# A change to a kernel

A Trainium2 kernel in raw Bass. Each change is traced through the code before it is run; then its result is given, and at the end why.

## The inputs

The reference program's inputs, by name, type and shape:

~~~text
L0_attn_x: float32 [4, 1024, 128]
L0_attn_Wq: float32 [128, 128]
L0_attn_Wk: float32 [128, 128]
L0_attn_Wv: float32 [128, 128]
L0_attn_Wo: float32 [128, 128]
L0_attn_W_down_kv: float32 [128, 32]
L0_attn_W_up_k: float32 [32, 128]
L0_attn_W_up_v: float32 [32, 128]
L0_ffn_w_router: float32 [128, 8]
L0_ffn_fc1_w: float32 [8, 128, 256]
L0_ffn_fc2_w: float32 [8, 128, 128]
L0_ffn_gate_w: float32 [128, 256]
L0_ffn_up_w: float32 [128, 256]
L0_ffn_down_w: float32 [256, 128]
~~~

## The kernel

This version passes the check below. Parts that the changes do not touch are left out, as marked.

~~~python
from contextlib import ExitStack
import numpy as np
import concourse.bass as bass
from concourse import mybir
F32 = mybir.dt.float32
BF16 = mybir.dt.bfloat16
I32 = mybir.dt.int32
U32 = mybir.dt.uint32
ALU = mybir.AluOpType
ACT = mybir.ActivationFunctionType
AX_X = mybir.AxisListType.X
P = 128
HEADS = 16
HD = 8
CLAMP = 10000.0
DECAY_RATE = 0.01 * 0.01
# ... lines 17 to 19 left out
NPART = 3
TERMS = NPART * NPART * HD
def shape_constants(S, D):
    pos = np.arange(S, dtype=np.float64) - S // 2
    rows = np.stack([np.exp(-DECAY_RATE * pos), np.exp(DECAY_RATE * pos)]).astype(np.float32)
# ... lines 25 to 31 stand in the diff
    band = np.exp(-DECAY_RATE * np.abs(c - j - (S - P))).astype(np.float32)
    return rows, pack, band
def block_kernel(nc, x, Wq, Wk, Wv, Wo, Wd, Wuk, Wuv, Wr, fc1, fc2, gate_w, up_w, down_w,
                 decay_rows, const_pack, decay_band, out):
    B, S, D = x.shape
    L = Wd.shape[1]
    E, _, F2 = fc1.shape
    F = F2 // 2
    NT = S // P
    HALF = S // 2
    CT = HALF // P
    PAIRS = B * HEADS // 2
    PPB = HEADS // 2
    NCH = B * 2
    NE = E + gate_w.shape[1] // F
    SCALE = float(np.float32(1.0) / (np.sqrt(np.float32(D)) + np.float32(1e-8)))
    NORM_LIMIT = (SCORE_LIMIT / SCALE) ** 2
    assert D == P and HEADS * HD == P and F == P and S == 1024 and PPB == NT and NE == E + 2
# ... lines 50 to 52 left out
    parts_dram = nc.dram_tensor("parts_dram", (2, NPART, B * P, 2 * S), BF16, kind="Internal").ap()
    raw_dram = nc.dram_tensor("raw_dram", (2, B * P, S), F32, kind="Internal").ap()
    with ExitStack() as ctx:
        def sb(name, shape, dt=F32):
            return ctx.enter_context(nc.sbuf_tensor(name, shape, dt))
        def sem(name):
            return ctx.enter_context(nc.semaphore(name))
        xT = sb("xT", [P, B * S])
        attn_pair = xT[:, :].rearrange("t (p g c d) -> t p g c d", p=PAIRS, g=4, c=CT)
        attn_chunk = xT[:, :].rearrange("t (b x h c d) -> t b h c x d", b=B, x=HEADS, h=2, c=CT)
        qT = sb("qT", [P, B * S])
        kT = sb("kT", [P, B * S])
        qkT = (qT, kT)
        V_all = sb("V_all", [P, PAIRS, NT, 2 * HD])
        stacks = sb("stacks", [P, 3 * 2 * 2 * 2 * S], BF16)
        sv = stacks[:, :].rearrange("r (u k h v s) -> r u k h v s", u=3, k=2, h=2, v=2)
        probs = sb("probs", [P, 6, S])
        stage = sb("stage", [P, 2, NPART, 2 * S], BF16)
        ptmp = sb("ptmp", [P, 2, S])
        rows_sb = sb("rows_sb", [P, 2, S])
        cpk = sb("cpk", [P, const_pack.shape[1]])
        Vring = sb("Vring", [P, 3, NT, 2, 32])
# ... lines 75 to 85 stand in the diff
        test = sb("test", [P, 8])
        testv = sb("testv", [P, 3 * NCH])
        flag = sb("flag", [1, 1], I32)
        Wo_sb = sb("Wo_sb", [P, D])
        Wr_sb = sb("Wr_sb", [P, E])
        late = stage[:, :, :, :].rearrange("p k a s -> p (k a s)").bitcast(F32)
        up_sb = late[:, 0:NE * 2 * F].rearrange("p (e n) -> p e n", e=NE)
        dn_sb = late[:, NE * 2 * F:NE * (2 * F + D)].rearrange("p (e n) -> p e n", e=NE)
        small = sb("small", [P, 512])
        ident = cpk[:, 0:P]
        diag_fix = cpk[:, P:2 * P]
        head_sum = cpk[:, 2 * P:2 * P + 32]
        lane8 = cpk[:, 2 * P + 32:2 * P + 64]
        ones = cpk[:, 2 * P + 64:2 * P + 65]
        x_tok = probs[:, 0:B, :]
        gflat = stacks[:, :].bitcast(F32)
        g_qk = gflat[0:HD, 0:4 * S].rearrange("d (k h s) -> d k h s", k=2, h=2)
        g_band = gflat[:, 4 * S:4 * S + 2 * S - P]
        g_q = gflat[0:HD, 6 * S:6 * S + P]
        g_scores, g_probs, g_pT = probs[:, 0, :], probs[:, 1, :], probs[:, 2, :]
# ... lines 106 to 112 stand in the diff
        ps = ctx.enter_context(nc.psum_tensor("ps", [P, 8, HALF], F32))
        bank = [ps[:, n, :] for n in range(8)]
# ... lines 115 to 126 stand in the diff
        pool_stored = [sem("pool_stored_q"), sem("pool_stored_k")]
        pairs_stored = sem("pairs_stored")
        stack_loaded = [sem(f"stack_loaded{u}") for u in range(3)]
        scores_ready, diag_done = sem("scores_ready"), sem("diag_done")
        score_slots_free, prob_slots_free, exp_done = sem("score_slots_free"), sem("prob_slots_free"), sem("exp_done")
        v_copied, o_evacuated, o_turned, rec_done, o_kept = (sem(n) for n in ("v_copied", "o_evacuated", "o_turned", "rec_done", "o_kept"))
        g_raw, g_loaded, g_band_in, g_dve, g_pe, g_act = (sem(n) for n in ("g_raw", "g_loaded", "g_band_in", "g_dve", "g_pe", "g_act"))
        apart_ticks = sem("apart_ticks")
        attn_done = sem("attn_done")
        c_x = [sem("chunk_x0"), sem("chunk_x1")]
        c_a, c_aT, c_aTk, c_wo, c_y = (sem(n) for n in ("a_gathered", "a_turned", "a_kept", "wo_ready", "y_done"))
        c_lgk, pool_const, ln_chain, ln2_chain, route_chain = (sem(n) for n in ("logits_kept", "pool_const", "ln_chain", "ln2_chain", "route_chain"))
        c_var, c_rstd, c_xn, c_xnT, c_xnTk, c_lg = (sem(n) for n in ("var_done", "rstd_done", "xn_done", "xn_turned", "xn_kept", "logits_ready"))
        c_gap, c_exp, c_w = sem("gap_done"), sem("gap_exp"), sem("route_done")
        e_up, e_silu, e_hid, e_dn, e_part, e_acc = (sem(n) for n in ("up_ready", "silu_done", "hidden_done", "down_ready", "part_done", "acc_done"))
        c_shared, c_var2, c_rstd2, c_out = sem("shared_done"), sem("var2_done"), sem("rstd2_done"), sem("out_done")
        c_store = [sem("stored0"), sem("stored1")]
        block = ctx.enter_context(nc.Block())
        BODY_PAIRS = 3
        TPP = 2 * NT
        TPB = BODY_PAIRS * TPP
# ... lines 148 to 154 stand in the diff
            eng.sem_inc(apart_ticks, 1)
        class Chain:
            def __init__(self, eng, s, per_call):
                self.eng, self.s, self.per_call = eng, s, per_call
            def start(self, call, offset=0):
                self.base, self.k = call * self.per_call + offset, 0
            def link(self, ins, wait=True):
                self.k += 1
                ins.then_inc(self.s, 1)
                if wait:
                    self.eng.wait_ge(self.s, self.base + self.k)
# ... lines 166 to 181 left out
        def _(sp):
            sp.dma_start(cpk[:, :], const_pack).then_inc(s_pack, 16)
# ... lines 184 to 188 left out
            sp.dma_start(Wq_sb[:, :], Wq).then_inc(s_wq, 16)
            for b in range(B):
                sp.dma_start(x_tok[:, b, :].rearrange("p (t d) -> p t d", t=NT), x_tiles[b]).then_inc(s_x[b], 16)
            for v in range(2):
                sp.dma_start(rows_sb[:, v, :], decay_rows[v:v + 1, :].to_broadcast([P, S])).then_inc(s_rows, 16)
# ... lines 194 to 216 stand in the diff
                        apart(sp)
                        sp.wait_ge(pairs_stored, i * 3 + (u + 1))
                        load_pair(i * 3 + u, u)
                for p in range(TAIL, PAIRS):
# ... lines 221 to 227 stand in the diff
                    sp.dma_start(raw_dram[n].rearrange("(b r) s -> r b s", b=B),
                                 qkT[n][:, :].rearrange("r (b s) -> r b s", b=B)).then_inc(g_raw, 16)
                sp.wait_ge(g_raw, 32)
                with sp.Fori(0, PAIRS) as p:
# ... lines 232 to 245 stand in the diff
                sp.dma_start(x_res[q].rearrange("p (t d) -> p t d", t=CT),
                             x_rows[bass.ds(c * HALF, HALF), :].rearrange("(t p) d -> p t d", p=P)).then_inc(c_x[q], 16)
            def chunk_store(c, q):
                sp.wait_ge(c_out, c + 1)
                sp.dma_start(out_rows[bass.ds(c * HALF, HALF), :].rearrange("(t p) d -> p t d", p=P),
                             outb[q].rearrange("p (t d) -> p t d", t=CT)).then_inc(c_store[q], 16)
            for q in range(2):
                sp.sem_inc(c_store[q], 16)
            chunk_io(0, 0, True)
            chunk_io(1, 1, True)
            with sp.Fori(0, NCH // 2 - 1) as i:
                for q in range(2):
                    chunk_io(i * 2 + (q + 2), q, False)
                    chunk_store(i * 2 + q, q)
            for q in range(2):
                chunk_store(NCH - 2 + q, q)
            for q in range(2):
# ... lines 263 to 299 stand in the diff
            def gather(c, b, q):
                if b is not None:
                    pool.wait_ge(c_xnTk, c)
                nc.gpsimd.tensor_copy(a_chunk[q].rearrange("t (o c h d) -> t o c h d", o=1, c=CT, h=HEADS),
                                      attn_chunk[:, bass.ds(0 if b is None else b, 1), q, :, :, :]).then_inc(c_a, 1)
# ... lines 305 to 313 stand in the diff
                    pool.wait_ge(e_part, c * E + (e + 1))
                    if e:
                        pool.wait_ge(e_acc, c * E + e)
# ... lines 317 to 337 stand in the diff
                    nc.scalar.activation(xT[:, b * S + h * HALF:b * S + (h + 1) * HALF], bank[h], ACT.Copy).then_inc(xT_copied, 1)
                for h in range(2):
                    if b:
                        act.wait_ge(norm_ready, 2 * b + h - 1)
                    for n in range(2):
                        act.wait_ge(qk_ready, 4 * b + 2 * h + n + 1)
                        src = bank[2 + 2 * h + n]
                        nc.scalar.activation(qkT[n][:, b * S + h * HALF:b * S + (h + 1) * HALF], src, ACT.Copy)
                        k = n * NCH + 2 * b + h
                        nc.scalar.activation(sq[:, h, n, :], src, ACT.Square, accum_out=sums[:, k:k + 1]).then_inc(qk_kept, 1)
                for h in range(2):
# ... lines 349 to 351 left out
                    k = 2 * NCH + 2 * b + h
                    nc.scalar.activation(sqv.rearrange("p (w t e) -> p w t e", w=PPB, t=CT),
                                         V_all[:, b * PPB:(b + 1) * PPB, CT * h:CT * (h + 1), :], ACT.Square,
# ... lines 355 to 357 left out
            with act.If(fits >= P):
                with act.Fori(0, ROUNDS) as i:
                    for m in range(TPB):
# ... lines 361 to 363 left out
                        nc.scalar.activation(probs[:, m % 6, :], slot[m % 3], ACT.Exp, scale=SCALE).then_inc(score_slots_free, 1)
                for m in range(TAIL * TPP, TILES):
# ... lines 366 to 368 left out
                    nc.scalar.activation(probs[:, m % 6, :], slot[m % 3], ACT.Exp, scale=SCALE).then_inc(score_slots_free, 1)
            with act.Else():
                with act.Fori(0, PAIRS * 2 * NT) as n:
# ... lines 372 to 374 left out
            def keep_a(c, q):
                act.wait_ge(c_aT, c + 1)
                nc.scalar.activation(aT[q], bank[6], ACT.Copy).then_inc(c_aTk, 1)
            def keep_x(c, q):
                act.wait_ge(c_xnT, c + 1)
                nc.scalar.activation(xnT[q], bank[6], ACT.Copy).then_inc(c_xnTk, 1)
            def step(c, b, q, last):
                for e in range(NE):
                    act.wait_ge(e_up, c * NE + (e + 1))
                    nc.scalar.activation(silu[e % 2], bank[e % 2], ACT.Silu).then_inc(e_silu, 1)
                    if e == 2 and not last:
                        keep_a(c + 1, 1 - q)
                    if e == 7 and not last:
# ... lines 388 to 398 stand in the diff
            pe.wait_ge(s_pack, 16)
            pe.wait_ge(wkv_added, 1)
            nc.tensor.transpose(bank[2][:, 0:P], Wkv_sb[:, 2, :], ident).then_inc(fold_done, 1)
            pe.wait_ge(fold_copied, 1)
            mm(bank[3][0:L, 0:P], Wd_sb[:, :], wfold[:, 0, :], start=True, stop=True).then_inc(fold_done, 1)
# ... lines 404 to 411 stand in the diff
                    pe.wait_ge(xT_copied, 2 * b)
                for h in range(2):
                    for t in range(CT):
                        last = nc.tensor.transpose(bank[h][:, t * P:(t + 1) * P],
                                                   x_tok[:, b, (h * CT + t) * P:(h * CT + t + 1) * P], ident)
                    last.then_inc(xT_ready, 1)
                for h in range(2):
                    pe.wait_ge(xT_copied, 2 * b + h + 1)
# ... lines 420 to 426 stand in the diff
                        pe.wait_ge(v_kept, 2 * b + h)
                    for t in range(CT):
                        k = b * S + (h * CT + t) * P
# ... lines 430 to 439 stand in the diff
            pe.wait_ge(flag_ready, 1)
            fits = pe.value_load(flag[0:1, 0:1], min_val=0, max_val=P)
            with pe.If(fits >= P):
                def score_tile(i, m):
                    u, kt, h = (m // TPP) % BODY_PAIRS, (m % TPP) // 2, m % 2
                    if m % TPP == 0:
                        pe.wait_ge(stack_loaded[u], (i + m // TPB) * LOADS + LOADS)
                    pe.wait_ge(score_slots_free, i * TPB + (m + 1))
                    cuts = sorted({0, kt * P, HALF, S})
                    for lo, hi in zip(cuts, cuts[1:]):
                        v = 0 if lo >= kt * P else 1
                        last = mm(slot[m % 3][:, lo:hi], sv[:, u, 1, h, v, kt * P:(kt + 1) * P], sv[:, u, 0, h, v, lo:hi],
                                  start=True, stop=True)
                    last.then_inc(scores_ready, 1)
                def output_group(i, g):
                    u, kt = (g // NT) % BODY_PAIRS, g % NT
                    if kt == 0:
                        pe.wait_ge(v_copied, i * BODY_PAIRS + (g // NT + 1))
                        if g:
                            pe.wait_ge(o_evacuated, i * BODY_PAIRS + g // NT)
                    pe.wait_ge(score_slots_free, i * TPB + (2 * g + 2 + FREE0))
                    for h in range(2):
                        for qh in range(2):
                            r = 32 * (2 * h + qh)
                            last = mm(bank[6][r:r + 32, :], Vring[:, u, kt, h, :],
                                      probs[:, (2 * g + h) % 6, qh * HALF:(qh + 1) * HALF], start=(kt == 0), stop=(kt == NT - 1))
                    last.then_inc(prob_slots_free, 1)
                def turn_output(i, p):
                    pe.wait_ge(o_evacuated, i * BODY_PAIRS + (p + 1))
# ... lines 469 to 508 left out
            def turn_a(c, q, first=False):
# ... lines 510 to 512 left out
                for t in range(CT):
                    last = nc.tensor.transpose(bank[6][:, t * P:(t + 1) * P], a_chunk[q][:, t * P:(t + 1) * P], ident)
                last.then_inc(c_aT, 1)
            def project(c, q, first=False):
                pe.wait_ge(c_aTk, c + 1)
                if not first:
                    pe.wait_ge(c_lgk, c)
                for t in range(CT):
                    last = mm(bank[7][:, t * P:(t + 1) * P], aT[q][:, t * P:(t + 1) * P], Wo_sb[:, :], start=True, stop=True)
                last.then_inc(c_wo, 1)
            def turn_x(c, q):
                pe.wait_ge(c_xn, c + 1)
                for t in range(CT):
                    last = nc.tensor.transpose(bank[6][:, t * P:(t + 1) * P], xn[q][:, t * P:(t + 1) * P], ident)
                last.then_inc(c_xnT, 1)
            def route(c, q):
                pe.wait_ge(c_xnTk, c + 1)
                pe.wait_ge(c_y, c + 1)
                for t in range(CT):
                    last = mm(bank[7][:, t * E:(t + 1) * E], xnT[q][:, t * P:(t + 1) * P], Wr_sb[:, :], start=True, stop=True)
                last.then_inc(c_lg, 1)
            def up(c, q, e):
                pe.wait_ge(e_hid, c * NE + (e + 1))
                if e == 0:
                    pe.wait_ge(c_xnTk, c + 1)
                mm(bank[e % 2], up_sb[:, e, 0:F], xnT[q], start=True, stop=True)
                mm(bank[2 + e % 2], up_sb[:, e, F:2 * F], xnT[q], start=True, stop=True).then_inc(e_up, 1)
            def down(c, e):
                pe.wait_ge(e_hid, c * NE + (e + 3))
                if e == 0:
                    pe.wait_ge(c_shared, c + 1)
                elif e >= 2:
                    pe.wait_ge(e_part, c * E + (e - 1))
                for t in range(CT):
                    last = mm(bank[4 + e % 2][:, t * P:(t + 1) * P], hid[e % 2][:, t * P:(t + 1) * P], dn_sb[:, e, :], start=True, stop=True)
                last.then_inc(e_dn, 1)
            def down_shared(c):
                pe.wait_ge(e_hid, c * NE + (NE + 2))
                pe.wait_ge(e_part, c * E + (E - 1))
                for t in range(CT):
                    mm(bank[4][:, t * P:(t + 1) * P], hid[0][:, t * P:(t + 1) * P], dn_sb[:, E, :], start=True, stop=False)
                    last = mm(bank[4][:, t * P:(t + 1) * P], hid[1][:, t * P:(t + 1) * P], dn_sb[:, E + 1, :], start=False, stop=True)
                last.then_inc(e_dn, 1)
            def step(c, b, q, last):
# ... lines 557 to 569 stand in the diff
                        if e == 6:
# ... lines 571 to 584 stand in the diff
            dve.wait_ge(s_wkv, 80)
            tt(Wkv_sb[:, 2, :], Wkv_sb[:, 0, :], Wkv_sb[:, 1, :], ALU.add).then_inc(wkv_added, 1)
            for u in range(3):
# ... lines 588 to 596 stand in the diff
                    nc.vector.tensor_copy(V_all[:, b * PPB:(b + 1) * PPB, CT * h:CT * (h + 1), :].rearrange("p w t e -> p t w e"),
# ... lines 598 to 627 stand in the diff
            link(ts(test[0:32, 0:1], testv[0:32, 2:3], NORM_LIMIT, None, ALU.is_le))
            dve.wait_ge(v_squared, 2 * B)
            dve.wait_ge(qk_kept, 4 * B)
            link(ts(testv[:, :], sums[:, :], SUM_LIMIT, None, ALU.is_le))
            link(nc.vector.tensor_reduce(test[:, 1:2], testv[:, :], AX_X, ALU.min))
            tt(test[:, 2:3], test[:, 0:1], test[:, 1:2], ALU.mult).then_inc(test_ready, 1)
# ... lines 634 to 637 left out
            with dve.If(fits >= P):
                def copy_v(i, p):
                    nc.vector.tensor_copy(Vring[:, p % 3, :, :, 0:HD],
                                          V_all[:, bass.ds(i * BODY_PAIRS + p, 1), :, :].rearrange("r o t (h d) -> r (o t) h d", h=2)).then_inc(v_copied, 1)
                def fix_diagonal(i, m):
                    kt = (m % TPP) // 2
                    dve.wait_ge(scores_ready, i * TPB + (m + 1))
                    d = slot[m % 3][:, kt * P:(kt + 1) * P]
                    tt(d, d, diag_fix, ALU.mult).then_inc(diag_done, 1)
                def evacuate(i, p):
                    dve.wait_ge(prob_slots_free, (i * BODY_PAIRS + (p + 1)) * NT + FREE0)
                    nc.vector.tensor_copy(osb[:, :], bank[6]).then_inc(o_evacuated, 1)
                def normalise(i, p):
                    dve.wait_ge(o_turned, i * BODY_PAIRS + (p + 1))
                    o = bank[7].rearrange("t (c g r) -> t g c r", c=CT, g=4)
                    rv = rec[:, :].rearrange("t (g c) -> t g c", g=4)
                    nc.vector.reciprocal(rv, o[:, :, :, HD]).then_inc(rec_done, 1)
                    dve.wait_ge(rec_done, i * BODY_PAIRS + (p + 1))
                    tt(attn_pair[:, bass.ds(i * BODY_PAIRS + p, 1), :, :, :].rearrange("t o g c d -> t (o g c) d"),
# ... lines 657 to 666 stand in the diff
                        copy_v(i, p + 1)
                dve.sem_inc(score_slots_free, FREE0)
                dve.sem_inc(prob_slots_free, FREE0)
                copy_v(0, 0)
                for m in range(7):
                    fix_diagonal(0, m)
# ... lines 673 to 677 left out
                evacuate(0, PAIRS - 1)
                normalise(0, PAIRS - 1)
                dve.wait_ge(o_kept, PAIRS)
                dve.sem_inc(attn_done, 1)
            with dve.Else():
                dve.wait_ge(g_band_in, 16)
                dve.sem_inc(g_dve, 1)
                chain = Chain(dve, g_dve, G_LINKS)
                with dve.Fori(0, PAIRS) as p:
                    dve.wait_ge(g_loaded, p * 32 + 32)
                    apart(dve)
                    for h in range(2):
                        with dve.Fori(0, NT) as t:
                            n = p * 16 + h * 8 + t
                            chain.start(n, 1)
                            chain.link(nc.vector.tensor_copy(g_q, g_qk[:, 0, h, bass.ds(t * P, P)]))
                            dve.wait_ge(g_pe, n * 3 + 1)
                            chain.link(ts(g_scores, slot[0], SCALE, -CLAMP, ALU.mult, ALU.max))
                            chain.link(ts(g_scores, g_scores, CLAMP, None, ALU.min))
                            chain.link(tt(g_scores, g_scores, g_band[:, bass.ds(t * -P + (S - P), S)], ALU.mult))
                            chain.link(ts(g_scores, g_scores, -CLAMP, CLAMP, ALU.max, ALU.min))
                            chain.link(nc.vector.tensor_reduce(g_stat[:, 0:1], g_scores, AX_X, ALU.max, negate=True))
                            dve.wait_ge(g_act, n + 1)
                            dve.wait_ge(g_pe, n * 3 + 2)
                            chain.link(nc.vector.tensor_copy(g_pT, slot[1]))
                            chain.link(nc.vector.reciprocal(g_stat[:, 2:3], g_stat[:, 1:2]))
                            dve.wait_ge(g_pe, n * 3 + 3)
                            chain.link(ts(xT[:, bass.ds(p * P + (h * 64) + t * HD, HD)], bank[4][:, 0:HD], g_stat[:, 2:3], None, ALU.mult))
                            chain.end()
                dve.sem_inc(attn_done, 1)
            ln = Chain(dve, ln_chain, 2)
            ln2 = Chain(dve, ln2_chain, 2)
# ... lines 710 to 723 left out
            def ln1_statistics(c, i, q):
# ... lines 725 to 727 left out
                tt(y_pre[q], bank[7], x_res[q], ALU.add).then_inc(c_y, 1)
                dve.wait_ge(c_y, c + 1)
                statistics(ln, y_pre[q], stats, mv, var, c_var)
            def ln1_rows(c, q):
                dve.wait_ge(c_rstd, c + 1)
                normal_rows(xn[q], y_pre[q], mv, rstd).then_inc(c_xn, 1)
            def route(c, q):
                rt.start(c)
                dve.wait_ge(c_lg, c + 1)
                nc.vector.tensor_copy(logits, bank[7][:, 0:CT * E].rearrange("t (c e) -> t c e", c=CT)).then_inc(c_lgk, 1)
# ... lines 738 to 741 left out
                rt.link(last)
                tt(gap, top8[:, :, 1], top8[:, :, 0], ALU.subtract).then_inc(c_gap, 1)
                for t in range(CT):
                    last = nc.vector.max_index(top_i[:, t, :], top8[:, t, :], logits[:, t, :])
                rt.link(last)
                rt.link(nc.vector.tensor_copy(idx_f, top_i))
                lanes = lane8.rearrange("t (c e) -> t c e", c=CT)
                tt(eq1, lanes, idx_f[:, :, 0:1].to_broadcast([P, CT, E]), ALU.is_equal)
                tt(eq2, lanes, idx_f[:, :, 1:2].to_broadcast([P, CT, E]), ALU.is_equal)
                dve.wait_ge(c_exp, c + 1)
                rt.link(ts(w2, gexp, 1.0, None, ALU.add))
                rt.link(nc.vector.reciprocal(w1, w2))
                rt.link(tt(w2, gexp, w1, ALU.mult))
                tt(eq1, eq1, w1.unsqueeze(2).to_broadcast([P, CT, E]), ALU.mult)
                rt.link(tt(eq2, eq2, w2.unsqueeze(2).to_broadcast([P, CT, E]), ALU.mult))
                rt.link(tt(weights[q], eq1, eq2, ALU.add))
                rt.end()
            def hidden(c, e):
                dve.wait_ge(e_silu, c * NE + (e + 1))
                tt(hid[e % 2], silu[e % 2], bank[2 + e % 2], ALU.mult).then_inc(e_hid, 1)
            def weigh(c, q, e):
                dve.wait_ge(e_dn, c * (E + 1) + (e + 1))
                if e >= 2:
# ... lines 765 to 774 stand in the diff
                    if not last:
                        if e == 3:
# ... lines 777 to 787 stand in the diff
                normal_rows(outb[q], outb[q], mv2, rstd2).then_inc(c_out, 1)
            dve.sem_inc(c_shared, 1)
# ... lines 790 to 800 stand in the diff
    import concourse.bacc as _bacc
    from concourse.bass_utils import run_bass_kernel_spmd as _run
    nc = _bacc.Bacc("TRN2", target_bir_lowering=False, num_devices=1)
    shape = inputs["L0_attn_x"].shape
    consts = dict(zip(("decay_rows", "const_pack", "decay_band"), shape_constants(shape[1], shape[2])))
    arrays, args = {}, []
    for name, a in [(n, inputs[n]) for n in _INS] + list(consts.items()):
        a = np.ascontiguousarray(a)
# ... lines 809 to 814 left out
~~~

## The check

Each version is built for the chip and then run in the instruction-level simulator with its race detector on. The run must end, and the outputs must be finite and agree with the reference within bounds. A version can fail by a data race, a semaphore race, a deadlock, NaN or inf, wrong values, a read of memory that it has not written, or a refusal by the build. The simulator fills memory that was never written with NaN and refuses most reads of bytes that still belong to an earlier tile. The race detector takes semaphore waits and drains, with what follows from them, as order. Queue order serves between TensorE's matmuls and transposes, except in the row-tile case below; on another engine it does not order a compute instruction's write after an earlier compute instruction's read, whatever the distance. It also counts as data races, when nothing orders them, two engines on one PSUM bank and 32-partition quadrant, reads included; two matmuls from different row tiles of one tiling mode into one bank and quadrant; and two Pool instructions in which different Q7 cores both read or both write the same 16 partitions, the cores being counted from each operand's start partition. A wait on an engine's compute instruction covers its earlier compute instructions. Most reads of SBUF or PSUM bytes last written under another tensor's name are refused, padding included.

## Change 1, to the kernel above

~~~diff
--- before.py
+++ after.py
@@ -25,7 +25,7 @@
     j, i = np.arange(P)[:, None].astype(np.float64), np.arange(P)[None, :].astype(np.float64)
     diag = np.exp(-2 * DECAY_RATE * np.maximum(j - i, 0.0))
     head_sum = np.zeros((P, 32))
-    head_sum[np.arange(D), np.arange(D) // HD] = 1.0
+    head_sum[np.arange(D), 2 * (np.arange(D) // (2 * HD)) + np.arange(D) % 2] = 1.0
     lane = np.tile(np.arange(8, dtype=np.float64), (P, 4))
     pack = np.concatenate([np.eye(P), diag, head_sum, lane, np.ones((P, 1))], axis=1).astype(np.float32)
     c = np.arange(2 * S - P, dtype=np.float64)[None, :]
@@ -75,11 +75,13 @@
         osb = sb("osb", [P, HALF])
         rec = sb("rec", [P, 16])
         Wq_sb = sb("Wq_sb", [P, D])
+        Wq_turned = sb("Wq_turned", [P, D])
         Wkv_sb = sb("Wkv_sb", [P, 3, D])
         Wd_sb = sb("Wd_sb", [P, L])
         Wu_sb = sb("Wu_sb", [L, 2, D])
         wfold = sb("wfold", [P, 4, D])
-        sq = ptmp[:, :, :].rearrange("p a (k s) -> p a k s", k=2)
+        sq = sb("sq", [P, 2, 2, HALF], BF16)
+        head_sum_h = sb("head_sum_h", [P, 32], BF16)
         sqv = osb[:, :]
         sums = sb("sums", [P, 3 * NCH])
         nmax = sb("nmax", [64, NCH])
@@ -106,7 +108,9 @@
         g_stat = test[:, 4:8]
         NB = HALF
         ev = [gflat[:, n * NB:(n + 1) * NB] for n in range(22)]
-        x_res, a_chunk, y_pre, xn, xnT, outb = (ev[2 * n:2 * n + 2] for n in range(6))
+        x_res = [ptmp[:, 0, q * NB:(q + 1) * NB] for q in range(2)]
+        a_chunk = [ptmp[:, 1, q * NB:(q + 1) * NB] for q in range(2)]
+        y_pre, xn, xnT, outb = (ev[2 * n:2 * n + 2] for n in range(4))
         silu, hid, part_e = (ev[12 + 2 * n:14 + 2 * n] for n in range(3))
         aT = ev[18:20]
         acc = ev[20:22]
@@ -115,12 +119,14 @@
         slot = [ps[:, 2 * n:2 * n + 2, :].rearrange("p a b -> p (a b)") for n in range(3)]
         s_pack, s_rows, s_wkv, s_wq, s_late = (sem(n) for n in ("pack_loaded", "rows_loaded", "wkv_loaded", "wq_loaded", "late_loaded"))
         s_x = [sem(f"x_loaded{b}") for b in range(B)]
+        wq_turned = sem("wq_turned")
         wkv_added, fold_done, fold_copied = sem("wkv_added"), sem("fold_done"), sem("fold_copied")
         xT_ready, xT_copied = sem("xT_ready"), sem("xT_copied")
         qk_ready, qk_kept = sem("qk_ready"), sem("qk_kept")
         v_ready, v_kept, v_squared = sem("v_ready"), sem("v_kept"), sem("v_squared")
         norm_ready, norm_maxed = sem("norm_ready"), sem("norm_maxed")
-        prep_chain, stage_ready, stage_stored = sem("prep_chain"), sem("stage_ready"), sem("stage_stored")
+        prep_chain, stage_stored = sem("prep_chain"), sem("stage_stored")
+        stage_ready = [sem("stage_ready_q"), sem("stage_ready_k")]
         test_ready, test_summed, flag_ready = sem("test_ready"), sem("test_summed"), sem("flag_ready")
         pad_zeroed = sem("pad_zeroed")
         pool_chain = sem("pool_chain")
@@ -148,7 +154,7 @@
         ROUNDS = (PAIRS - 2) // BODY_PAIRS
         TAIL = ROUNDS * BODY_PAIRS
         FREE0 = 3
-        LOADS = 2 * 9 * 16
+        LOADS = 2 * NPART * 16
         TILES = PAIRS * TPP
         G_LINKS = 9
         def apart(eng):
@@ -194,23 +200,24 @@
             sp.dma_start(Wo_sb[:, :], Wo).then_inc(s_late, 16)
             sp.dma_start(Wr_sb[:, :], Wr).then_inc(s_late, 16)
             for n in range(2):
-                sp.wait_ge(stage_ready, n + 1)
+                sp.wait_ge(stage_ready[n], 1)
                 sp.dma_start(parts_dram[n, :, 0:P, :].rearrange("a r s -> r a s"), stage[:, n, :, :]).then_inc(stage_stored, 16)
             def load_pair(p, u):
+                here = bass.ds(p * 2 * HD, 2 * HD)
                 for a in range(NPART):
-                    for b in range(NPART):
-                        r = (a * NPART + b) * HD
-                        for n, part in ((0, a), (1, b)):
-                            src = parts_dram[n, part, bass.ds(p * 2 * HD, 2 * HD), :].rearrange("(h d) s -> d h s", h=2)
-                            dst = sv[r:r + HD, u, n, :, :, :].rearrange("r h v s -> r h (v s)")
-                            sp.dma_start(dst, src).then_inc(stack_loaded[u], 16)
+                    rows = slice(a * NPART * HD, (a + 1) * NPART * HD)
+                    q_part = parts_dram[0, a:a + 1, here, :].rearrange("a (d h) s -> a d (h s)", h=2)
+                    k_parts = parts_dram[1, :, here, :].rearrange("b (d h) s -> b d (h s)", h=2)
+                    for n, src in ((0, q_part.to_broadcast([NPART, HD, 4 * S])), (1, k_parts)):
+                        dst = sv[rows, u, n, :, :, :].rearrange("r h v s -> r (h v s)")
+                        sp.dma_start(dst, src).then_inc(stack_loaded[u], 16)
+            sp.wait_ge(stage_stored, 32)
+            sp.wait_ge(pad_zeroed, 3)
+            for p in range(BODY_PAIRS):
+                load_pair(p, p)
             sp.wait_ge(flag_ready, 1)
             fits = sp.value_load(flag[0:1, 0:1], min_val=0, max_val=P)
             with sp.If(fits >= P):
-                sp.wait_ge(stage_stored, 32)
-                sp.wait_ge(pad_zeroed, 3)
-                for p in range(3):
-                    load_pair(p, p)
                 with sp.Fori(1, ROUNDS) as i:
                     for u in range(BODY_PAIRS):
                         sp.wait_ge(scores_ready, i * TPB + (u - 2) * TPP)
@@ -221,7 +228,10 @@
                     sp.wait_ge(scores_ready, (p - 2) * TPP)
                     sp.wait_ge(pairs_stored, p + 1)
                     load_pair(p, p % 3)
+                sp.wait_ge(pairs_stored, PAIRS)
             with sp.Else():
+                for u in range(BODY_PAIRS):
+                    sp.wait_ge(stack_loaded[u], LOADS)
                 sp.wait_ge(qk_kept, 4 * B)
                 sp.dma_start(g_band, decay_band).then_inc(g_band_in, 16)
                 for n in range(2):
@@ -232,14 +242,13 @@
                     sp.wait_ge(g_dve, p * (16 * G_LINKS) + 1)
                     for n in range(2):
                         sp.dma_start(g_qk[:, n, :, :],
-                                     raw_dram[n, bass.ds(p * 2 * HD, 2 * HD), :].rearrange("(h d) s -> d h s", h=2)).then_inc(g_loaded, 16)
+                                     raw_dram[n, bass.ds(p * 2 * HD, 2 * HD), :].rearrange("(d h) s -> d h s", h=2)).then_inc(g_loaded, 16)
             sp.wait_ge(stage_stored, 32)
             sp.dma_start(up_sb[:, 0:E, :], fc1.rearrange("e h n -> h e n")).then_inc(s_late, 16)
             sp.dma_start(dn_sb[:, 0:E, :], fc2.rearrange("e i h -> i e h")).then_inc(s_late, 16)
             sp.dma_start(up_sb[:, E:NE, 0:F], gate_w.rearrange("h (j n) -> h j n", j=2)).then_inc(s_late, 16)
             sp.dma_start(up_sb[:, E:NE, F:2 * F], up_w.rearrange("h (j n) -> h j n", j=2)).then_inc(s_late, 16)
             sp.dma_start(dn_sb[:, E:NE, :], down_w.rearrange("(j i) h -> i j h", j=2)).then_inc(s_late, 16)
-            sp.wait_ge(attn_done, 1)
             def chunk_io(c, q, first):
                 if not first:
                     sp.wait_ge(c_y, c - 1)
@@ -263,37 +272,45 @@
                 sp.wait_ge(c_store[q], 16 * NCH // 2 + 16)
         @block.gpsimd
         def _(pool):
+            def split(src, n, v, k0):
+                tab = rows_sb[:, v ^ n, :]
+                hi, mid, lo = (stage[:, n, a, v * S:(v + 1) * S] for a in range(NPART))
+                f, r = ptmp[:, 0, :], ptmp[:, 1, :]
+                nc.gpsimd.tensor_tensor(f, src, tab, ALU.mult).then_inc(pool_chain, 1)
+                nc.gpsimd.tensor_tensor(hi, src, tab, ALU.mult).then_inc(pool_chain, 1)
+                pool.wait_ge(pool_chain, k0 + 2)
+                nc.gpsimd.tensor_tensor(r, f, hi, ALU.subtract).then_inc(pool_chain, 1)
+                nc.gpsimd.tensor_tensor(mid, f, hi, ALU.subtract).then_inc(pool_chain, 1)
+                pool.wait_ge(pool_chain, k0 + 4)
+                nc.gpsimd.tensor_tensor(lo, r, mid, ALU.subtract).then_inc(pool_chain, 1)
+                pool.wait_ge(pool_chain, k0 + 5)
+            pool.wait_ge(s_wq, 16)
+            for h in range(2):
+                nc.gpsimd.tensor_copy(Wq_turned[:, :].rearrange("p (g d h) -> p h g d", g=PPB, h=2)[:, h],
+                                      Wq_sb[:, :].rearrange("p (g h d) -> p h g d", g=PPB, h=2)[:, h]).then_inc(wq_turned, 1)
+            pool.wait_ge(s_rows, 32)
+            pool.wait_ge(qk_kept, 4)
+            split(kT[:, 0:S], 1, 0, 0)
+            split(kT[:, 0:S], 1, 1, 5)
+            pool.sem_inc(stage_ready[1], 1)
             pool.wait_ge(flag_ready, 1)
             fits = pool.value_load(flag[0:1, 0:1], min_val=0, max_val=P)
             with pool.If(fits >= P):
                 pool.wait_ge(stage_stored, 32)
-                pool.wait_ge(s_rows, 32)
                 pool.sem_inc(pairs_stored, PPB)
                 with pool.Fori(1, B) as b:
                     for n in range(2):
                         for v in range(2):
-                            k0 = b * 20 + (n * 10 + v * 5 - 20)
-                            src = qkT[n][:, bass.ds(b * S, S)]
-                            tab = rows_sb[:, v ^ n, :]
-                            hi, mid, lo = (stage[:, n, a, v * S:(v + 1) * S] for a in range(NPART))
-                            f, r = ptmp[:, 0, :], ptmp[:, 1, :]
-                            nc.gpsimd.tensor_tensor(f, src, tab, ALU.mult).then_inc(pool_chain, 1)
-                            nc.gpsimd.tensor_tensor(hi, src, tab, ALU.mult).then_inc(pool_chain, 1)
-                            pool.wait_ge(pool_chain, k0 + 2)
-                            nc.gpsimd.tensor_tensor(r, f, hi, ALU.subtract).then_inc(pool_chain, 1)
-                            nc.gpsimd.tensor_tensor(mid, f, hi, ALU.subtract).then_inc(pool_chain, 1)
-                            pool.wait_ge(pool_chain, k0 + 4)
-                            nc.gpsimd.tensor_tensor(lo, r, mid, ALU.subtract).then_inc(pool_chain, 1)
-                            pool.wait_ge(pool_chain, k0 + 5)
+                            split(qkT[n][:, bass.ds(b * S, S)], n, v, b * 20 + (n * 10 + v * 5 - 10))
                             apart(pool)
                         pool.dma_start(parts_dram[n, :, bass.ds(b * P, P), :].rearrange("a r s -> r a s"),
                                        stage[:, n, :, :]).then_inc(pool_stored[n], 16)
                     for n in range(2):
                         pool.wait_ge(pool_stored[n], b * 16)
                     pool.sem_inc(pairs_stored, PPB)
+                pool.wait_ge(o_kept, PPB)
             with pool.Else():
-                pool.nop()
-            pool.wait_ge(attn_done, 1)
+                pool.wait_ge(attn_done, 1)
             nc.gpsimd.memset(mhalf, -0.5).then_inc(pool_const, 1)
             nc.gpsimd.memset(ebase, float(np.e)).then_inc(pool_const, 1)
             pool.wait_ge(pool_const, 2)
@@ -305,9 +322,11 @@
             def ln_power(c):
                 pool.wait_ge(c_var, c + 1)
                 nc.gpsimd.tensor_tensor(rstd, var, mhalf, ALU.pow).then_inc(c_rstd, 1)
-            def step(c, b, q, last):
+            def step(c, b, q, last, previous=True):
                 if not last:
                     gather(c + 1, b + q, 1 - q)
+                if previous:
+                    finish(c - 1)
                 pool.wait_ge(c_gap, c + 1)
                 nc.gpsimd.tensor_tensor(gexp, ebase, gap, ALU.pow).then_inc(c_exp, 1)
                 for e in range(E):
@@ -317,21 +336,27 @@
                     nc.gpsimd.tensor_tensor(acc[q], xn[q] if e == 0 else acc[q], part_e[e % 2], ALU.add).then_inc(e_acc, 1)
                     if e == 2 and not last:
                         ln_power(c + 1)
+            def finish(c):
                 pool.wait_ge(c_var2, c + 1)
                 nc.gpsimd.tensor_tensor(rstd2, var2, mhalf, ALU.pow).then_inc(c_rstd2, 1)
             gather(0, None, 0)
             ln_power(0)
+            step(0, 0, 0, False, previous=False)
             with pool.Fori(0, NCH // 2 - 1) as i:
-                for q in range(2):
-                    step(i * 2 + q, i, q, False)
-            for q in range(2):
-                step(NCH - 2 + q, NCH // 2 - 1, q, q == 1)
+                step(i * 2 + 1, i, 1, False)
+                step(i * 2 + 2, i + 1, 0, False)
+            step(NCH - 1, NCH // 2 - 1, 1, True)
+            finish(NCH - 1)
         @block.scalar
         def _(act):
-            for n, (dst, src) in enumerate(((wfold[:, 0, :], bank[2][:, 0:P]), (wfold[0:L, 1, :], bank[3][0:L, 0:P]),
-                                            (wfold[:, 2, :], bank[4][:, 0:P]), (wfold[:, 3, :], bank[5][:, 0:P]))):
-                act.wait_ge(fold_done, n + 1)
-                nc.scalar.activation(dst, src, ACT.Copy).then_inc(fold_copied, 1)
+            def turned(ap, order):
+                return [ap.rearrange(f"p ({order}) -> p h g d", g=PPB, h=2)[:, h] for h in range(2)]
+            k_weight = list(zip(turned(wfold[:, 2, :], "g d h"), turned(bank[4][:, 0:P], "g h d")))
+            for done, copies in ((1, [(wfold[:, 0, :], bank[2][:, 0:P])]), (2, [(wfold[0:L, 1, :], bank[3][0:L, 0:P])]),
+                                 (3, k_weight), (4, [(wfold[:, 3, :], bank[5][:, 0:P])])):
+                act.wait_ge(fold_done, done)
+                for dst, src in copies:
+                    nc.scalar.activation(dst, src, ACT.Copy).then_inc(fold_copied, 1)
             for b in range(B):
                 for h in range(2):
                     act.wait_ge(xT_ready, 2 * b + h + 1)
@@ -388,11 +413,11 @@
                         keep_x(c + 1, 1 - q)
             keep_a(0, 0)
             keep_x(0, 0)
+            step(0, 0, 0, False)
             with act.Fori(0, NCH // 2 - 1) as i:
-                for q in range(2):
-                    step(i * 2 + q, i, q, False)
-            for q in range(2):
-                step(NCH - 2 + q, NCH // 2 - 1, q, q == 1)
+                step(i * 2 + 1, i, 1, False)
+                step(i * 2 + 2, i + 1, 0, False)
+            step(NCH - 1, NCH // 2 - 1, 1, True)
         @block.tensor
         def _(pe):
             mm = nc.tensor.matmul
@@ -404,8 +429,8 @@
             pe.wait_ge(fold_copied, 2)
             for n in range(2):
                 mm(bank[4 + n][:, 0:P], wfold[0:L, 1, :], Wu_sb[:, n, :], start=True, stop=True).then_inc(fold_done, 1)
-            pe.wait_ge(fold_copied, 4)
-            pe.wait_ge(s_wq, 16)
+            pe.wait_ge(fold_copied, 5)
+            pe.wait_ge(wq_turned, 2)
             for b in range(B):
                 pe.wait_ge(s_x[b], 16)
                 if b:
@@ -420,7 +445,7 @@
                     if b:
                         pe.wait_ge(qk_kept, 4 * (b - 1) + 2 * h + 2)
                     rhs = xT[:, b * S + h * HALF:b * S + (h + 1) * HALF]
-                    mm(bank[2 + 2 * h], Wq_sb[:, :], rhs, start=True, stop=True).then_inc(qk_ready, 1)
+                    mm(bank[2 + 2 * h], Wq_turned[:, :], rhs, start=True, stop=True).then_inc(qk_ready, 1)
                     mm(bank[3 + 2 * h], wfold[:, 2, :], rhs, start=True, stop=True).then_inc(qk_ready, 1)
                 for h in range(2):
                     if b or h:
@@ -430,10 +455,9 @@
                         last = mm(bank[7][:, t * P:(t + 1) * P], xT[:, k:k + P], wfold[:, 3, :], start=True, stop=True)
                     last.then_inc(v_ready, 1)
                     pe.wait_ge(qk_kept, 4 * b + 2 * h + 2)
-                    if b or h:
-                        pe.wait_ge(norm_maxed, 2 * b + h)
+                    pe.wait_ge(norm_maxed, 2 * b + h + 1)
                     for n in range(2):
-                        last = mm(bank[6][32 * n:32 * n + 32, :], head_sum, sq[:, h, n, :], start=True, stop=True)
+                        last = mm(bank[6][32 * n:32 * n + 32, :], head_sum_h[:, :], sq[:, h, n, :], start=True, stop=True)
                     last.then_inc(norm_ready, 1)
             pe.wait_ge(test_ready, 1)
             mm(bank[0][0:1, 0:1], test[:, 2:3], ones, start=True, stop=True).then_inc(test_summed, 1)
@@ -557,13 +581,14 @@
                 up(c, q, 0)
                 for e in range(1, NE):
                     up(c, q, e)
-                    if not last:
-                        if e == 3:
-                            project(c + 1, 1 - q)
-                        if e == 9:
+                    if not last and e == 3:
+                        project(c + 1, 1 - q)
+                    if e < E:
+                        down(c, e - 1)
+                    if e == NE - 1:
+                        down(c, E - 1)
+                        if not last:
                             route(c + 1, 1 - q)
-                    if e < NE - 1:
-                        down(c, e - 1)
                     if not last:
                         if e == 1:
                             turn_a(c + 1, 1 - q)
@@ -571,14 +596,15 @@
                             turn_x(c + 1, 1 - q)
                 down_shared(c)
             turn_a(0, 0, first=True)
+            pe.wait_ge(attn_done, 1)
             project(0, 0, first=True)
             turn_x(0, 0)
             route(0, 0)
+            step(0, 0, 0, False)
             with pe.Fori(0, NCH // 2 - 1) as i:
-                for q in range(2):
-                    step(i * 2 + q, i, q, False)
-            for q in range(2):
-                step(NCH - 2 + q, NCH // 2 - 1, q, q == 1)
+                step(i * 2 + 1, i, 1, False)
+                step(i * 2 + 2, i + 1, 0, False)
+            step(NCH - 1, NCH // 2 - 1, 1, True)
         @block.vector
         def _(dve):
             tt, ts = nc.vector.tensor_tensor, nc.vector.tensor_scalar
@@ -588,9 +614,15 @@
                 nc.vector.memzero(sv[64:P, u].rearrange("r k h v s -> r (k h v s)").bitcast(F32)).then_inc(pad_zeroed, 1)
             nc.vector.memset(Vring[:, :, :, :, :], 0.0).then_inc(prep_chain, 1)
             nc.vector.memset(test[:, 0:1], 1.0).then_inc(prep_chain, 1)
+            dve.wait_ge(s_pack, 16)
+            nc.vector.tensor_copy(head_sum_h[:, :], head_sum).then_inc(norm_maxed, 1)
             dve.wait_ge(prep_chain, 1)
             nc.vector.memset(Vring[:, :, :, :, HD:HD + 1], 1.0).then_inc(prep_chain, 1)
-            k = 3
+            links = [3]
+            def link(ins):
+                links[0] += 1
+                ins.then_inc(prep_chain, 1)
+                dve.wait_ge(prep_chain, links[0])
             for b in range(B):
                 for h in range(2):
                     dve.wait_ge(v_ready, 2 * b + h + 1)
@@ -598,30 +630,20 @@
                                           bank[7].rearrange("p (t w e) -> p t w e", t=CT, w=PPB)).then_inc(v_kept, 1)
                     dve.wait_ge(norm_ready, 2 * b + h + 1)
                     nc.vector.reduce_max(nmax[:, 2 * b + h:2 * b + h + 1], bank[6][0:64, :], AX_X).then_inc(norm_maxed, 1)
-                n, v = b // 2, b % 2
-                dve.wait_ge(qk_kept, 4)
-                dve.wait_ge(s_rows, 32)
-                hi, mid, lo = (stage[:, n, a, v * S:(v + 1) * S] for a in range(NPART))
-                f, r = probs[:, 4, :], probs[:, 5, :]
-                for ins in (lambda: tt(f, qkT[n][:, 0:S], rows_sb[:, v ^ n, :], ALU.mult),
-                            lambda: nc.vector.tensor_copy(hi, f),
-                            lambda: tt(r, f, hi, ALU.subtract),
-                            lambda: nc.vector.tensor_copy(mid, r)):
-                    ins().then_inc(prep_chain, 1)
-                    k += 1
-                    dve.wait_ge(prep_chain, k)
-                ins = tt(lo, r, mid, ALU.subtract)
-                ins.then_inc(prep_chain, 1)
-                k += 1
-                dve.wait_ge(prep_chain, k)
-                if v == 1:
-                    dve.sem_inc(stage_ready, 1)
-            def link(ins):
-                nonlocal_k[0] += 1
-                ins.then_inc(prep_chain, 1)
-                dve.wait_ge(prep_chain, nonlocal_k[0])
-            nonlocal_k = [k]
-            dve.wait_ge(norm_maxed, 2 * B)
+                if b < 2:
+                    v = b
+                    dve.wait_ge(qk_kept, 4)
+                    dve.wait_ge(s_rows, 32)
+                    hi, mid, lo = (stage[:, 0, a, v * S:(v + 1) * S] for a in range(NPART))
+                    f, r = probs[:, 4, :], probs[:, 5, :]
+                    link(tt(f, qT[:, 0:S], rows_sb[:, v, :], ALU.mult))
+                    link(nc.vector.tensor_copy(hi, f))
+                    link(tt(r, f, hi, ALU.subtract))
+                    link(nc.vector.tensor_copy(mid, r))
+                    link(tt(lo, r, mid, ALU.subtract))
+                    if v == 1:
+                        dve.sem_inc(stage_ready[0], 1)
+            dve.wait_ge(norm_maxed, 2 * B + 1)
             link(nc.vector.reduce_max(testv[0:64, 0:1], nmax[:, :], AX_X))
             link(nc.vector.tensor_copy(testv[0:32, 1:2], testv[32:64, 0:1]))
             link(tt(testv[0:32, 2:3], testv[0:32, 0:1], testv[0:32, 1:2], ALU.mult))
@@ -657,10 +679,10 @@
                        o[:, :, :, 0:HD].rearrange("t g c d -> t g c d"),
                        rv.unsqueeze(3).to_broadcast([P, 4, CT, HD]), ALU.mult).then_inc(o_kept, 1)
                 def tile_step(i, m, final=False):
-                    fix_diagonal(i, m)
                     r, p = m % TPP, m // TPP
                     if r == 3:
                         evacuate(i, p - 1)
+                    fix_diagonal(i, m)
                     if r == 6:
                         normalise(i, p - 1)
                     if r == 10 and not (final and p == PAIRS - 1):
@@ -765,10 +787,12 @@
                     dve.wait_ge(e_acc, c * E + (e - 1))
                 tt(part_e[e % 2].rearrange("t (c d) -> t c d", c=CT), bank[4 + e % 2].rearrange("t (c d) -> t c d", c=CT),
                    weights[q][:, :, e:e + 1].to_broadcast([P, CT, P]), ALU.mult).then_inc(e_part, 1)
-            def step(c, i, q, last):
+            def step(c, i, q, last, previous=True):
                 for e in range(NE):
                     hidden(c, e)
                     if e == 1:
+                        if previous:
+                            finish(c - 1, 1 - q)
                         route(c, q)
                     if 1 <= e <= E:
                         weigh(c, q, e - 1)
@@ -777,11 +801,12 @@
                             ln1_statistics(c + 1, i + q, 1 - q)
                         if e == 4:
                             ln1_rows(c + 1, 1 - q)
-                ln2.start(c)
                 dve.wait_ge(e_dn, c * (E + 1) + (E + 1))
                 dve.wait_ge(e_acc, c * E + E)
                 dve.wait_ge(c_store[q], i * 16 + 16)
                 tt(outb[q], bank[4], acc[q], ALU.add).then_inc(c_shared, 1)
+            def finish(c, q):
+                ln2.start(c)
                 dve.wait_ge(c_shared, c + 2)
                 statistics(ln2, outb[q], stats2, mv2, var2, c_var2)
                 dve.wait_ge(c_rstd2, c + 1)
@@ -790,11 +815,12 @@
             dve.sem_inc(e_hid, 2)
             ln1_statistics(0, 0, 0)
             ln1_rows(0, 0)
+            step(0, 0, 0, False, previous=False)
             with dve.Fori(0, NCH // 2 - 1) as i:
-                for q in range(2):
-                    step(i * 2 + q, i, q, False)
-            for q in range(2):
-                step(NCH - 2 + q, NCH // 2 - 1, q, q == 1)
+                step(i * 2 + 1, i, 1, False)
+                step(i * 2 + 2, i + 1, 0, False)
+            step(NCH - 1, NCH // 2 - 1, 1, True)
+            finish(NCH - 1, 1)
 _INS = ["L0_attn_x", "L0_attn_Wq", "L0_attn_Wk", "L0_attn_Wv", "L0_attn_Wo", "L0_attn_W_down_kv", "L0_attn_W_up_k",
         "L0_attn_W_up_v", "L0_ffn_w_router", "L0_ffn_fc1_w", "L0_ffn_fc2_w", "L0_ffn_gate_w", "L0_ffn_up_w", "L0_ffn_down_w"]
 def kernel(**inputs):
~~~

### Trace

1. The hunks, in order:
   - `head_sum` gets a new column rule.
   - New `Wq_turned`, bf16 `sq` (no longer in `ptmp`), `head_sum_h`.
   - `x_res`, `a_chunk` move into `ptmp`; `y_pre, xn, xnT, outb` become `ev[0:8]`.
   - New semaphores `wq_turned`, `stage_ready[2]`. `LOADS` becomes 96.
   - SP: `load_pair` uses 6 DMAs, the first three pairs load before the flag, `pairs_stored` and `stack_loaded` waits are added, `attn_done` is dropped.
   - Pool: `split` for k of batch 0, weight turn, `o_kept` wait, deferred `finish`.
   - ACT: K weight copied in two halves. ACT, PE, DVE and Pool peel chunk 0.
   - PE: later `down(7)`, `turn_a` before `attn_done`.
   - DVE: `head_sum_h`, q split only, `evacuate` before `fix_diagonal`, `finish` in the next step.

2. Head order. `Wq_turned` is written as `(g d h)` from `(g h d)`, so projected row is 16g+2d+h. `wfold[:, 2, :]` gets the same order from `bank[4]`. `head_sum` gives column 2*(r//16)+r%2: r=17 gives 3, which is g=1, h=1. The DRAM reads use `(d h)` in both branches. V keeps its order, so outputs keep theirs. The layouts agree.

3. Weight semaphores. `fold_copied` receives 1, 1, 2, 1, so PE's waits of 1, 2, 5 hold; the third fold is copied by increments 3 and 4. `wq_turned` reaches 2 after both Pool copies, which wait `s_wq` 16. Every byte of `Wq_turned` is written before PE reads it.

4. Does `norm_maxed` still order bank 6? The `head_sum_h` copy, after `s_pack`, makes it 1. At (0,0) PE waits 1; the reduce makes it 2; at (0,1) PE waits 2. At the last of B=4, PE waits 8, and DVE finally waits 9 = 2B+1. `head_sum_h` and bf16 `sq` are both bf16 operands into fp32 PSUM. ACT rewrites `sq[:, h]` after `norm_ready` 2b+h-1, which is exactly the reader of batch b-1.

5. Splits. Pool's k0 is 0, then 5; in the loop b=1 gives 10, 15, 20, 25, and b=2 starts at 30. Twenty increments per batch agree. `f` is rewritten only after `k0 + 5`. DVE writes `stage[:, 0]`, Pool `stage[:, 1]`, each announced by its own semaphore. The DVE `links` counter starts at 3 after three memset increments and every link waits. `f, r` in `probs` 4 and 5 do not meet `x_tok` in 0..3.

6. `load_pair`. Destination rows for a=1 are 24..47, four contiguous runs of 1024 bf16 each. `q_part` is [1, 8, 4096] broadcast to [3, 8, 4096]: row (b, d) gets q part a. K gets part b. Elements: 24*4096 on both sides. Source repetition is allowed by the Trainium skill's DMA page, and the destination steps partitions in dim 0 only. Source and destination ranks differ; the printed lines show no builder rule against that, so some risk remains. Six DMAs times 16 is 96 = `LOADS`.

7. Early loads. Can they race the zeroing of rows 64..127? `pad_zeroed` 3 precedes them. `stage_stored` 32 precedes the reads of DRAM rows 0..47; later Pool stores go to rows from 128. No prep operand lives in `stacks`. In the Else branch, `stack_loaded[u]` 96 for each slot precedes writes of `g_band`. This closes.

8. SP without `attn_done`. `x_res` is `ptmp[:, 0]`, last used by `split`. In the fast branch `pairs_stored` totals 8 + 3*8 = 32 = PAIRS, and each increment follows Pool's waits. In Else, `stage_stored` 32 follows `stage_ready[1]`, after the only splits. The `stage` overwrite by late weights has the same cover.

9. Gather before the end of attention. `o_kept` 8 means pairs 0..7, that is `xT` columns 0..1023, exactly batch 0 of `attn_chunk`. DVE goes on writing columns from 1024. Chunk 1 is batch 0 too. Chunk 2 gathers b+q = 0+1 = batch 1 and needs `c_xnTk` 2, reached only after chunk 0's `project`, itself behind PE's `attn_done`. PE transposes into bank 6 before `attn_done`; the last `turn_output` waits `o_evacuated` 32, and DVE's `normalise` reads bank 7, another bank. `aT[0]` overwrites slot u=2 of `stacks`, after `c_aT`, which covers earlier PE reads.

10. Moved `down(7)`. PE now issues up(8), up(9), down(7), route. up(9) waits `e_hid` c*10+10, which is hidden(7) given the initial 2. DVE does hidden(8), then weigh(7) waits for down(7), then hidden(9). Could hidden(9) overwrite `hid[1]` under down(7)? weigh(7) stands between. up(9) needs nothing after hidden(7), so no cycle. `route(c+1)` needs `keep_x` at ACT e=7 and `c_y`, both earlier; its bank 7 was read by the y add.

11. Deferred `finish`. Step 1: Pool gathers chunk 2, then `finish(0)` waits `c_var2` 1. DVE at e=1 waits `c_shared` 2, already reached, computes statistics, waits `c_rstd2` 1. Then both go to `route` and `gexp` in the same order. The next write of `mv2` follows a wait on `c_shared`, incremented by a later DVE instruction, so the earlier read is covered. SP: store(0) waits `c_out` 1 in step 1, then io(3) is issued, needed at step 2 e=3. io(4) follows store(1) in step 2, needed in step 3. Outer trips are 3, covering chunks 1..6; 7 is peeled, with `finish(7)`. Store waits `i * 16 + 16` keep i = c//2.

12. `evacuate` before `fix_diagonal` at r=3. It needs group 8p-1, tiles to 16p-1, whose diagonals are done. Diagonals through 16p+2 let PE score up to 16p+5. A cycle needs PE to place group 8p-1 after score_tile(16p+6). The interleaving is in left-out lines; the printed ring already makes exp(16p+4) need that group, so at most one tile position would be fatal. Nothing printed shows it.

13. Space, with B=4: xT, qT, kT 49152; V_all 16384; stacks 49152; probs and stage 24576 each; ptmp, rows 16384; the rest, with the new 4672, about 22.5 KB. The sum is near 203 KB against about 212,800 bytes. It fits.

14. No fault is found. The riskiest new access is Pool's early gather and `turn_a` into bank 6, closed by `o_kept` PPB and by `pe.wait_ge(o_evacuated, i * BODY_PAIRS + (p + 1))`. Residual risks are the unseen PE interleaving and the rank mismatch in `load_pair`. The forecast is a pass.

Verdict before the run: it passes the check (chance of passing: 82 in 100).

### Result

The version passed the check.

## Why change 1 passed

A near version failed with a data race:

~~~text
PsumBankConflict: PSUM bank conflict (core 0): PE WRITE(ps) and the earlier DVE READ(ps) both use PSUM bank 7, partitions 0-31, and nothing orders them: the earlier instruction is DVE instruction #682 and engine PE is only synchronized with DVE instructions through #680.
Prior Instruction I-3305 : DVE TensorTensor wait:S[rec_done]>=32 out=[dt.float32@xT_set+3968:[[4096, 128], [1, 128]]] in=[dt.float32@ps_set+3584:[[4096, 128], [32, 4], [128, 4], [1, 8]], dt.float32@rec_set:[[16, 128], [1, 16], [0, 8]]] op=AluOpType.mult  update:S[o_kept]++1
[cut]
~~~

From that version to this one:

~~~diff
--- before.py
+++ after.py
@@ -597,4 +597,5 @@
                 down_shared(c)
             turn_a(0, 0, first=True)
+            pe.wait_ge(attn_done, 1)
             project(0, 0, first=True)
             turn_x(0, 0)
~~~

The weakest place is the handover from attention to `project(0, 0, first=True)`. Its matmuls write bank 7, and the last `normalise` reads bank 7 on the vector engine. Pool's early gather waits only for `o_kept` at `PPB`, so chunk 0's `c_aT` and `c_aTk` can complete while pair 31 is still being normalised. With `first=True`, `project` also skips its `c_lgk` wait.

The line that closes this is `pe.wait_ge(attn_done, 1)`. DVE increments that semaphore in the fast branch only after `dve.wait_ge(o_kept, PAIRS)`, so the multiply that reads bank 7 has completed.

The near version lacks exactly this wait. Its message names a DVE multiply with `rec_done>=32`, output offset 3968 = 31 × 128 (pair 31), and PSUM input offset 3584 = 7 × 512 (bank 7). PE was synchronized only through #680, and the read is #682. The cut message does not name the PE write; it is likely the first matmul of `project(0, 0, first=True)`.

The deciding rule is in the message and in the Trainium skill's PSUM page: two engines on one bank and 32-partition quadrant need an order. `turn_a` may precede the wait because it writes bank 6, whose last evacuation PE already awaits through `o_evacuated`.

On a chip. No chip run of this version is shown, and a pass in the simulator leaves that open.

The trace in hindsight. Step 9 came closest: it places chunk 0's `project` behind `attn_done`. It cites this for the chunk 2 gather and notes bank 7 only as "another bank" than `turn_a`'s. It never checks `project`'s write to bank 7, and step 14 names bank 6 as the riskiest access, so the main risk is closed only in part.

Step 6 is false in "four contiguous runs of 1024 bf16 each": with `u` and `n` fixed, `(h v s)` is one contiguous run of 4096 bf16 per row.

The pass settles step 6's rank doubt for the build and step 12's doubt about a deadlock. Step 12 rested on left-out PE interleaving and ACT waits. The message's 4096-wide `xT` and `rec_done>=32` support the assumed B=4.

To carry over. When work of the next phase is moved ahead of a phase-end wait, list the PSUM bank of each instruction on both sides of that wait. Here bank 6 could go ahead, while the first write to bank 7 had to stay behind the last DVE read.
